# A change to a kernel

A Trainium2 kernel in raw Bass. Each change is traced through the code before it is run; then its result is given, and at the end why.

## The inputs

From the reference program:

~~~python
kernel_name = 'mk_decoder_preln_d2_seqx_r4_43e170'
~~~

The reference program's inputs, by name, type and shape:

~~~text
x: float32 [16, 112, 256]
ctx_1024: float32 [16, 375, 256]
mask_Bx1x1xS2_ik0: int32 [16, 1, 1, 375]
L0_attn_Wq: float32 [256, 1024]
L0_attn_bq: float32 [1024]
L0_attn_Wk: float32 [256, 1024]
L0_attn_bk: float32 [1024]
L0_attn_Wv: float32 [256, 1024]
L0_attn_bv: float32 [1024]
L0_attn_Wo: float32 [1024, 256]
L0_attn_bo: float32 [256]
L0_xattn_W_out: float32 [256, 256]
L0_ffn_n1_w: float32 [256]
L0_ffn_n2_w: float32 [256]
L0_ffn_wq: float32 [256, 256]
L0_ffn_wk: float32 [256, 256]
L0_ffn_wv: float32 [256, 256]
L0_ffn_wo: float32 [256, 256]
L0_ffn_qn_w: float32 [16]
L0_ffn_kn_w: float32 [16]
L0_ffn_gate_w: float32 [4, 256]
L0_ffn_e0_up: float32 [512, 256]
L0_ffn_e0_down: float32 [256, 512]
L0_ffn_e1_w1: float32 [512, 256]
L0_ffn_e1_w2: float32 [512, 256]
L0_ffn_e1_down: float32 [256, 512]
L0_ffn_e2_l1: float32 [512, 256]
L0_ffn_e2_l2: float32 [512, 512]
L0_ffn_e2_l3: float32 [512, 512]
L0_ffn_e2_l4: float32 [256, 512]
L0_ffn_e3_down: float32 [256, 256]
L0_ffn_e3_up: float32 [512, 256]
L0_ffn_e3_out: float32 [256, 512]
L1_attn_W_dq: float32 [256, 64]
L1_attn_W_uq: float32 [64, 256]
L1_attn_W_dkv: float32 [256, 64]
L1_attn_W_uk: float32 [64, 256]
L1_attn_W_uv: float32 [64, 256]
L1_attn_W_o: float32 [256, 256]
L1_xattn_q_w: float32 [256, 256]
L1_xattn_q_b: float32 [256]
L1_xattn_k_w: float32 [256, 256]
L1_xattn_k_b: float32 [256]
L1_xattn_v_w: float32 [256, 256]
L1_xattn_v_b: float32 [256]
L1_xattn_o_w: float32 [256, 256]
L1_xattn_o_b: float32 [256]
L1_ffn_packed_weight: int32 [16384]
L1_ffn_weight_scale: float32 [1]
L1_ffn_bias: float32 [256]
~~~

## The kernel

This version passes the check below. Parts that the changes do not touch are left out, as marked.

~~~python
from contextlib import ExitStack
import numpy as np
import concourse.bass as bass
from concourse import mybir
F32 = mybir.dt.float32
BF16 = mybir.dt.bfloat16
I32 = mybir.dt.int32
F32R = mybir.dt.float32r
ALU = mybir.AluOpType
ACT = mybir.ActivationFunctionType
AX_X = mybir.AxisListType.X
P = 128
B, S, D = 16, 112, 256
H, HD = 16, 16
SC = 375
SCP = SC + SC % 2
KC, NKC = 125, 3
LD = 64
LW = H * LD
# ... lines 20 to 25 left out
QUAD = 4
QN = QUAD * S
BIG = 1e30
SLOT = 32
# ... lines 30 to 35 left out
C_ID = 0
C_TRI = C_ID + P
C_CAUSAL = C_TRI + S
C_BAND = C_CAUSAL + S
C_BM = C_BAND + S
# ... lines 41 to 47 stand in the diff
    r = np.arange(S)
    c[:S, C_TRI:C_TRI + S] = r[:, None] <= r[None, :]
    c[:S, C_CAUSAL:C_CAUSAL + S] = np.where(r[None, :] <= r[:, None], 0, -BIG)
    c[:S, C_BAND:C_BAND + S] = np.where((r[None, :] <= r[:, None]) & (r[None, :] >= r[:, None] - WINDOW), 0, -BIG)
    p = np.arange(P)
    c[:, C_BM:C_BM + 8] = p[:, None] // HD == np.arange(8)[None, :]
    half = HD // 2
    freqs = (1.0 / 10000.0 ** (np.arange(half, dtype=np.float32) / half)).astype(np.float32)
    ang = r.astype(np.float32)[:, None] * freqs[None, :]
    c[:S, C_COS:C_COS + HD] = np.tile(np.cos(ang), (1, 2))
# ... lines 58 to 63 stand in the diff
class Counter:
    def __init__(self, sem, base):
        self.sem, self.base = sem, base
    def at(self, value):
        return value + self.base if not isinstance(value, int) else max(value, 0) and value + self.base
def least(a, b):
    return min(a, b) if isinstance(a, int) else a
def batches(eng, body, ahead, behind=1, first=1):
    n = 6 if ahead == 1 else 5
    for b in range(-ahead, 2 * first + 1):
        body(b, b % 2, b // 2)
    with eng.Fori(first, n + 1) as i:
# ... lines 76 to 87 left out
def decoder_kernel(nc, T, out):
    ctx = ExitStack()
    with ctx:
        def sb(name, shape, dt=F32):
            return ctx.enter_context(nc.sbuf_tensor(name, shape, dt))
        def sems(prefix, names):
            return {n: Counter(ctx.enter_context(nc.semaphore(f"{prefix}_{n}")), 0) for n in names.split()}
        banks = ctx.enter_context(nc.psum_tensor("banks", [P, 8, 512], F32))
        pb = [banks[:, i, :] for i in range(8)]
        cst = sb("cst", [P, C_END])
        ident = cst[:, C_ID:C_ID + P]
        X = sb("X", [S, B * D])
# ... lines 100 to 112 left out
        def xb_(b, lo=0, hi=D):
            return X[:, bass.ds(b * D + lo, hi - lo)]
        def yb_(b, lo=0, hi=D):
            return Y[:, bass.ds(b * D + lo, hi - lo)]
        room = sb("room", [P, 4 * 2048 + 1024 + D])
        wq0, wk0, wv0 = (room[:, i * 2048:(i + 1) * 2048].rearrange("p (k n) -> p k n", k=KT) for i in range(3))
        wo0 = room[:, 3 * 2048:4 * 2048].rearrange("p (k n) -> p k n", k=LW // P)
        bv0 = room[0:S, 8192:8192 + LW]
        bo0 = room[0:S, 8192 + LW:8192 + LW + D]
# ... lines 122 to 140 left out
        mask_i = sb("mask_i", [B, SC], I32)
        mask_f = sb("mask_f", [B, SC])
        area = sb("area", [P, AREA])
        top = [0]
        def take(parts, n, pattern=None, **dims):
            a = area[0:parts, top[0]:top[0] + n]
            top[0] += n
            assert top[0] <= AREA
            return a.rearrange(pattern, **dims) if pattern else a
        mask_scratch = nc.dram_tensor("mask_scratch", (B, SC), F32, kind="Internal").ap()
        ld = sems("ld", "x0 x cst bias a0 a1 a2 a3 bo wx mask c1 c2 gate e0 e1 e2 e3 d4 e5 b5 f6 pk")
        pre = sems("pre", "masks bias1 pad scale m1 av rowbias scratch tern enc kn bx b6 cv")
        A = sems("A", "mv pc xn xb xt xte pg pj ex ph sg sm nd chain den nm ot oe wd xu")
        Bs = sems("B", "vr xq qs ue ut sg nb mt me mr st ex pv den nm ot oe kt ke cp0 cp1 cp2 cp3 cv0 cv1")
# ... lines 155 to 160 left out
        Ds = sems("D", "pc c ce")
# ... lines 162 to 186 left out
        def ln_apply(s, b, dst, n_pc, src_free):
# ... lines 188 to 190 left out
            return nc.vector.tensor_scalar(dst, xb_(b), mv[:, 0:1], rstd[:, 1:2], ALU.subtract, ALU.mult)
        def transposes(src, parts, n, dst):
            for k in range(n):
                last = nc.tensor.transpose(dst[:, k * parts:(k + 1) * parts], src[:, k * P:(k + 1) * P],
                                           ident[0:parts, 0:parts])
            return last
        def products(dst, lhs, rhs):
            for k, (a, w) in enumerate(zip(lhs, rhs)):
                last = nc.tensor.matmul(dst, a, w, start=(k == 0), stop=(k == len(lhs) - 1))
# ... lines 200 to 205 left out
        a_v = take(S, H * (LD + 1), "p (h e) -> p h e", h=H)
        a_at = take(S, H * S)
# ... lines 208 to 211 left out
        NUM = [(0, 6), (6, 12), (12, 16)]
        top[0] = 0
        b_u = take(P, 4 * S)
# ... lines 215 to 221 stand in the diff
        b_cv = [take(KC, NKC * H * 17, "p (c h e) -> p c h e", c=NKC, h=H)]
        low = [0]
        def beside_y(parts, n, pattern=None, **dims):
            a = Y_room[0:parts, low[0]:low[0] + n]
            low[0] += n
            assert low[0] <= B * D
            return a.rearrange(pattern, **dims) if pattern else a
        b_in = [beside_y(KC, NKC * D, "p (c n) -> p c n", c=NKC) for _ in range(2)]
        b_cv.append(beside_y(KC, NKC * H * 17, "p (c h e) -> p c h e", c=NKC, h=H))
# ... lines 231 to 238 stand in the diff
        c_sq = take(S, 2 * D)
        c_t2, c_z = take(S, 2 * D), take(S, 2 * D)
        c_qk = take(S, 2 * D)
        c_ss, c_r = take(S, 32), take(S, 32)
        c_qT = [take(P, KT * S, "p (k s) -> p k s", k=KT) for _ in range(2)]
        c_kT = take(P, KT * S, "p (k s) -> p k s", k=KT)
        c_kbd = [take(P, KT * 8 * S, "p (k j s) -> p k j s", k=KT, j=8) for _ in range(2)]
        c_v = [take(S, H * 17, "p (h e) -> p h e", h=H) for _ in range(2)]
        c_p, c_pT = (take(S, H * S) for _ in range(2))
        c_nb, c_rc = take(S, H), take(S, H)
# ... lines 249 to 251 left out
        c_cT = [take(P, S) for _ in range(2)]
        c_junk = take(S, D)
        knbm, qn4 = take(P, 8), take(P, 1)
        e_ctx = [c_h_ for c_h_ in (room[:, i * KT * S:(i + 1) * KT * S].rearrange("p (k s) -> p k s", k=KT) for i in range(2))]
        top[0] = 0
        m_xfT = take(P, KT * B * S, "p (k n) -> p k n", k=KT)
        g_xf = [take(S, D) for _ in range(2)]
# ... lines 259 to 263 left out
        m_g, m_s, m_u, m_t = (take(P, 2 * QN, "p (g n) -> p g n", g=2) for _ in range(4))
        m_h0, m_h1, m_ha, m_hb = (room[:, i * FT * QN:(i + 1) * FT * QN].rearrange("p (k n) -> p k n", k=FT) for i in range(4))
        m_hc = room[:, 4 * FT * QN:4 * FT * QN + KT * QN].rearrange("p (k n) -> p k n", k=KT)
        m_hd = take(P, FT * QN, "p (k n) -> p k n", k=FT)
        top[0] = 0
        f_xn = room[0:S, 1024:1024 + B * D]
        f_q = [take(S, D) for _ in range(2)]
        f_s, f_sc = take(S, 2 * B), take(S, B)
        f_xT = [take(P, S).bitcast(BF16).rearrange("p (k s) -> p k s", k=KT) for _ in range(2)]
        def wload(eng, dst, name, sem):
            src = T[name].rearrange("(k p) n -> p k n", p=P)
            eng.dma_start(dst, src).then_inc(sem.sem, 16)
        def bcast(eng, dst, name, sem, parts=S):
            eng.dma_start(dst, T[name].partition_broadcast(parts)).then_inc(sem.sem, 16)
        @block.sync
        def _(sp):
            x_rows, x_out = T["x"].rearrange("b s d -> s b d"), X[:, :].rearrange("s (b d) -> s b d", b=B)
            sp.dma_start(x_out[:, 0:2], x_rows[:, 0:2]).then_inc(ld["x0"].sem, 16)
            sp.dma_start(cst[:, :], T["consts"]).then_inc(ld["cst"].sem, 16)
            wload(sp, wq0, "Wq", ld["a0"])
            sp.dma_start(bqk0[:, 0:8], T["bq"]).then_inc(ld["bias"].sem, 16)
            sp.dma_start(bqk0[:, 8:16], T["bk"]).then_inc(ld["bias"].sem, 16)
# ... lines 286 to 291 left out
            sp.dma_start(mask_i[:, :], T["mask"]).then_inc(ld["mask"].sem, 16)
# ... lines 293 to 299 left out
            sp.dma_start(n12[:, :], T["n12"]).then_inc(ld["c2"].sem, 16)
            for i, n in enumerate(("qn", "kn")):
                for r in range(8):
                    sp.dma_start(qkn[HD * r:HD * r + HD, i:i + 1], T[n]).then_inc(ld["c2"].sem, 16)
            wload(sp, gate[:, :, :], "gate", ld["gate"])
            sp.wait_ge(pre["scratch"].sem, 16)
# ... lines 306 to 312 stand in the diff
            def values(b, u):
                src = T["ctx"][bass.ds(b, 1)].rearrange("o (c p) n -> (o p) c n", p=KC)
                sp.dma_start(b_in[u], src).then_inc(Bs[f"cv{u}"].sem, 16)
            for n in range(2):
                values(n, n)
            sp.wait_ge(pre["bx"].sem, 1)
            for n in range(4):
                context(n, n)
# ... lines 321 to 328 stand in the diff
                if on(b + 1) and on(b - 1):
                    sp.wait_ge(Bs["vr"].sem, Bs["vr"].at(b))
                    values(b + 1, (w + 1) % 2)
            by_four(sp, ctx_loads, 0, 1)
            for name, dst, sem in (("e0_up", up0, "e0"), ("e0_down", dn0, "e0"), ("l1", l1, "e2"),
# ... lines 334 to 336 left out
                wload(sp, dst[:, :, :], name, ld[sem])
# ... lines 338 to 340 left out
            sp.dma_start(wuqk[0:64, 0, :], T["W_uq"]).then_inc(ld["d4"].sem, 16)
            sp.dma_start(wuqk[64:128, 1, :], T["W_uk"]).then_inc(ld["d4"].sem, 16)
            sp.dma_start(wuv[64:128, :], T["W_uv"]).then_inc(ld["d4"].sem, 16)
# ... lines 344 to 346 left out
            for name, dst in (("q_w", wq5), ("k_w", wk5), ("v_w", wv5), ("o_w", wo5)):
                wload(sp, dst, name, ld["e5"])
            for i, name in enumerate(("q_b", "k_b", "v_b", "o_b")):
                bcast(sp, b5[:, i, :], name, ld["b5"])
            sp.dma_start(packed[:, :, :], T["packed"].rearrange("(k p) o -> p k o", p=P)).then_inc(ld["pk"].sem, 16)
            bcast(sp, wscale[:, :], "wscale", ld["f6"])
            bcast(sp, b6[:, :], "bias", ld["f6"])
            def window_loads(b, u, half):
# ... lines 355 to 358 left out
                src = T["ctxT"][bass.ds(b, 1), :, 0:S].rearrange("o (k p) s -> (o p) k s", p=P)
                sp.dma_start(e_ctx[u], src).then_inc(Es[f"k{u}"].sem, 16)
            batches(sp, window_loads, 1)
            def stores(b, u, half):
# ... lines 363 to 365 left out
                sp.dma_start(out[bass.ds(b, 1)].rearrange("o s d -> (o s) d"), xb_(b)).then_inc(Fs["st"].sem, 16)
# ... lines 367 to 369 left out
        def _(pe):
            T3 = nc.tensor
            def phase_a(b, u, half):
# ... lines 373 to 396 left out
                def scores(x):
# ... lines 398 to 400 left out
                    for j in range(4):
                        m = 4 * x + j
                        for e in range(2):
                            r = LD * e
                            last = T3.matmul(pb[2 + e][0:S, j * S:(j + 1) * S], a_k[r:r + LD, m * S:(m + 1) * S],
# ... lines 406 to 423 left out
                if on(b):
                    pe.wait_ge(A["nm"].sem, A["nm"].at(3 * b))
                    pe.wait_ge(A["pj"].sem, A["pj"].at(6 * b + 6))
                    for h in range(H):
# ... lines 428 to 431 left out
                        last = T3.matmul(pb[4 + n][0:S, o:o + LD + 1], a_at[:, h * S:(h + 1) * S], a_v[:, h, :],
# ... lines 433 to 435 left out
            pe.wait_ge(ld["cst"].sem, 16)
            batches(pe, phase_a, 1)
            def phase_b(b, w, quarter):
                if on(b - 2):
                    weighted(b - 2, 0, w % 2)
                if on(b):
                    scores_b(b, 0, w, quarter)
                if on(b - 1):
                    pe.wait_ge(Bs["nb"].sem, Bs["nb"].at(8 * b))
# ... lines 445 to 451 stand in the diff
                if on(b - 3):
                    pe.wait_ge(Bs["nm"].sem, Bs["nm"].at(b - 2))
                    pe.wait_ge(Bs["me"].sem, Bs["me"].at(least(b, B)))
                    transposes(b_o, S, KT, pb[7]).then_inc(Bs["ot"].sem, 1)
# ... lines 456 to 467 left out
                if on(b + 1):
                    pe.wait_ge(Bs["xn"].sem, Bs["xn"].at(b + 2))
                    pe.wait_ge(Bs["xu"].sem, Bs["xu"].at(b - 2))
                    if isinstance(b, int) and b < 3:
                        pe.wait_ge(Bs["me"].sem, Bs["me"].at(b))
                        pe.wait_ge(Bs["ke"].sem, 1)
                    for k in range(QUAD):
                        last = T3.transpose(pb[7][:, k * S:(k + 1) * S], b_xs[:, k * P:(k + 1) * P], ident[0:S, 0:S])
# ... lines 476 to 487 left out
                if on(b - 2):
                    pe.wait_ge(Bs["ue"].sem, Bs["ue"].at(b - 1))
                    pe.wait_ge(Bs["qs"].sem, Bs["qs"].at(least(b + 2, B)))
                    if isinstance(b, int) and b + 1 >= B:
                        pe.wait_ge(Bs["xu"].sem, Bs["xu"].at(b - 2))
                        pe.wait_ge(Bs["me"].sem, Bs["me"].at(min(b, B)))
                    for t in range(4):
                        last = T3.transpose(pb[7][0:S, t * P:(t + 1) * P], b_u[:, t * S:(t + 1) * S], ident)
# ... lines 496 to 498 left out
            def scores_b(b, k, w, quarter):
                if k == 0:
                    pe.wait_ge(Bs[f"cp{w}"].sem, Bs[f"cp{w}"].at(16 * 5 * (quarter + 1)))
                    pe.wait_ge(Bs["qs"].sem, Bs["qs"].at(b + 1))
                for r in range(4):
# ... lines 504 to 522 stand in the diff
                pe.wait_ge(Bs["ex"].sem, Bs["ex"].at(6 * b + 3 * (g + 1)))
                if t == 0:
                    pe.wait_ge(Bs["ue"].sem, Bs["ue"].at(b))
                    pe.wait_ge(Bs["vr"].sem, Bs["vr"].at(b + 1))
                    if isinstance(b, int) and b == 0:
                        pe.wait_ge(pre["b6"].sem, 1)
                for c in range(NKC):
                    for j in range(4):
                        n = 2 * (t % 2) + j // 2
                        last = T3.matmul(pb[6][32 * j:32 * j + 17, t * S:(t + 1) * S], b_cv[v][:, c, 4 * t + j, :],
# ... lines 533 to 537 left out
            for c in range(NKC):
                last = T3.transpose(pb[7][0:KC, c * B:(c + 1) * B], mask_f[:, c * KC:(c + 1) * KC], ident[0:B, 0:B])
            last.then_inc(Bs["kt"].sem, 1)
            by_four(pe, phase_b, 1, 3)
            def attention(s, mask, project_qk, project_v, qk_read, to_columns, w_out, dst_out, col_g=2):
                def body(b, u, half):
                    for g in range(5):
                        if g < 4 and on(b):
# ... lines 546 to 551 left out
                            T3.matmul(pb[2 + g % 2][0:S, 0:4 * S], c_qT[u][:, k, :],
                                      c_kbd[u][:, k, j:j + 4, :].rearrange("p j s -> p (j s)"),
                                      start=True, stop=False)
                            T3.matmul(pb[2 + g % 2][0:S, 0:4 * S], ident_b[:, :], mask,
                                      start=False, stop=True).then_inc(s["sg"].sem, 1)
                        if g < 4 and on(b - 1):
# ... lines 558 to 562 left out
                            for j in range(4):
                                h = 4 * g + j
                                last = T3.transpose(pb[4 + g % 2][0:S, j * S:(j + 1) * S],
                                                    c_p[:, h * S:(h + 1) * S], ident[0:S, 0:S])
                            last.then_inc(s["tp"].sem, 1)
                        if g > 0 and on(b - 1):
# ... lines 569 to 575 left out
                            for j in range(4):
                                h = 4 * v + j
                                last = T3.matmul(pb[6][32 * j:32 * j + 17, v * S:(v + 1) * S], c_v[1 - u][:, h, :],
# ... lines 579 to 581 left out
                        if g == 0 and on(b - 2):
# ... lines 583 to 585 left out
                            for t in range(4):
                                last = T3.transpose(pb[7][0:S, t * P:(t + 1) * P], c_u[:, t * S:(t + 1) * S], ident)
# ... lines 588 to 633 left out
            def gate_of(i):
                pe.wait_ge(G["xte"].sem, G["xte"].at(QUAD * (i + 1)))
                if i > 1:
                    pe.wait_ge(G["ls"].sem, G["ls"].at(i - 1))
                products(pb[6 + i % 2][0:4, 0:QN], [gate[:, k, :] for k in range(KT)],
                         [m_xfT[:, k, i * QN:(i + 1) * QN] for k in range(KT)]).then_inc(G["lt"].sem, 1)
            def logits():
                pe.wait_ge(G["ls"].sem, G["ls"].at(B // QUAD))
# ... lines 642 to 656 left out
            def phase_m(i, first):
                use = [0]
                def up(w, m, src, kn, ready):
# ... lines 660 to 665 left out
                    products(pb[n % 4][:, 0:QN], [w[:, k, m * P:(m + 1) * P] for k in range(kn)],
                             [src(k) for k in range(kn)]).then_inc(M["up"].sem, 1)
                    if first:
                        beside(n)
                def xf(k):
                    return m_xfT[:, k, bass.ds(i * QN, QN)]
                def down(w, hsrc, e, ready):
                    for sem, v in ready:
                        pe.wait_ge(sem.sem, sem.at(v))
                    for j in range(QUAD):
                        n = e * QUAD + j
                        if not first or n >= 4:
# ... lines 678 to 703 left out
            pe.wait_ge(G["xte"].sem, G["xte"].at(QUAD))
            phase_m(0, True)
            with pe.Fori(1, B // QUAD) as i:
# ... lines 707 to 712 left out
            def d_columns(b, u):
                pe.wait_ge(Ds["ce"].sem, Ds["ce"].at(b + 1))
                pe.wait_ge(Ds["qe"].sem, Ds["qe"].at(b))
                for n in range(4):
                    last = T3.matmul(pb[7][:, n * S:(n + 1) * S], wuqk[:, n // 2, (n % 2) * P:(n % 2 + 1) * P],
# ... lines 718 to 748 left out
        def _(pool):
            g_ = nc.gpsimd
            for i, v in enumerate((-0.5, 1e-5, RMS_EPS, 1.0 / HD, 1.0 / D)):
                g_.memset(kcol[:, i, :], v).then_inc(pre["scale"].sem, 1)
            g_.memset(b_cv[0][:, :, :, HD:HD + 1], 1.0).then_inc(pre["pad"].sem, 1)
            pool.wait_ge(pre["scale"].sem, 5)
            pool.wait_ge(ld["cst"].sem, 16)
            g_.memset(wuqk[:, :, :], 0.0).then_inc(pre["pad"].sem, 1)
            pool.wait_ge(pre["pad"].sem, 2)
            g_.memset(wuv[:, :], 0.0).then_inc(pre["pad"].sem, 1)
            def spread_values(b, u, half):
                pool.wait_ge(Bs[f"cv{u}"].sem, Bs[f"cv{u}"].at(16 * (half + 1)))
                pool.wait_ge(Bs["pv"].sem, Bs["pv"].at(2 * (b - 1)))
                heads = b_in[u].rearrange("p c (h e) -> p c h e", h=H)
                zero = cst[0:KC, C_LT:C_LT + 1].unsqueeze(1).unsqueeze(2).to_broadcast([KC, NKC, H, HD])
                g_.tensor_tensor(b_bias[u], b_mt[:, bass.ds(b * NKC, NKC)],
                                 cst[0:KC, C_LT:C_LT + 1].to_broadcast([KC, NKC]), ALU.add)
                g_.tensor_tensor(b_cv[u][:, :, :, 0:HD], heads, zero, ALU.add).then_inc(Bs["vr"].sem, 1)
            def phase_a(b, u, half):
                if on(b + 1):
                    ln_rstd(A, b + 1, 2)
                    pool.wait_ge(A["xn"].sem, A["xn"].at(b + 2))
                    pool.wait_ge(ld["bo"].sem, 16)
                    g_.tensor_tensor(xb_(b + 1), xb_(b + 1), bo0, ALU.add).then_inc(A["xb"].sem, 1)
# ... lines 773 to 778 stand in the diff
            batches(pool, phase_a, 1)
            def phase_b(b, u, half):
                if on(b - 1):
                    spread_values(b - 1, 1 - u, half - 1 + u)
# ... lines 783 to 786 left out
            def keys(s, b, v, kbm):
                pool.wait_ge(s["qe"].sem, s["qe"].at(b + 1))
                for k in range(KT):
                    g_.tensor_tensor(c_kbd[v][:, k, :, :], c_kT[:, k, :].unsqueeze(1).to_broadcast([P, 8, S]),
                                     kbm.unsqueeze(2).to_broadcast([P, 8, S]), ALU.mult).then_inc(s["kb"].sem, 1)
            def phase_c(b, u, half):
                if on(b + 3):
# ... lines 794 to 796 left out
                    g_.tensor_tensor(rstd[:, 2:3], rstd[:, 1:2], rstd[:, 1:2], ALU.mult).then_inc(Cs["pc"].sem, 1)
                    pool.wait_ge(Cs["pc"].sem, Cs["pc"].at(6 * n + 3))
                    g_.tensor_tensor(rstd[:, 3:4], rstd[:, 2:3], mv[:, 1:2], ALU.mult).then_inc(Cs["pc"].sem, 1)
                    pool.wait_ge(Cs["pc"].sem, Cs["pc"].at(6 * n + 4))
                    g_.tensor_tensor(rstd[:, 4:5], rstd[:, 3:4], kcol[:, 2, 0:1], ALU.add).then_inc(Cs["pc"].sem, 1)
                    pool.wait_ge(Cs["pc"].sem, Cs["pc"].at(6 * n + 5))
                    g_.tensor_tensor(rstd[:, 5:6], rstd[:, 4:5], kcol[:, 0, 0:1], ALU.pow).then_inc(Cs["pc"].sem, 1)
                if on(b + 1):
                    keys(Cs, b + 1, 1 - u, knbm)
                if on(b + 2):
# ... lines 807 to 809 left out
                    g_.tensor_tensor(c_r, c_ss, kcol[:, 2, :], ALU.add).then_inc(Cs["rc"].sem, 1)
                    pool.wait_ge(Cs["rc"].sem, Cs["rc"].at(n + 1))
                    g_.tensor_tensor(c_r, c_r, kcol[:, 0, :], ALU.pow).then_inc(Cs["r"].sem, 1)
            pool.wait_ge(Bs["xu"].sem, Bs["xu"].at(B))
            g_.memset(c_v[0][:, :, HD:HD + 1], 1.0)
            g_.memset(c_v[1][:, :, HD:HD + 1], 1.0).then_inc(pre["cv"].sem, 1)
# ... lines 816 to 820 left out
            g_.tensor_tensor(sums, sums, kcol[:, 4, 0:B], ALU.mult).then_inc(G["pc"].sem, 1)
            pool.wait_ge(G["pc"].sem, G["pc"].at(1))
            g_.tensor_tensor(sums, sums, kcol[:, 2, 0:B], ALU.add).then_inc(G["pc"].sem, 1)
            pool.wait_ge(G["pc"].sem, G["pc"].at(2))
            g_.tensor_tensor(factors, sums, kcol[:, 0, 0:B], ALU.pow).then_inc(G["pc"].sem, 1)
            def phase_g(b, u, half):
                g_.tensor_tensor(xb_(b), xb_(b), yb_(b), ALU.add).then_inc(G["xy"].sem, 1)
            pool.wait_ge(Cs["xu"].sem, Cs["xu"].at(B))
            batches(pool, phase_g, 0, 0)
            def normalise(s, bias):
                def body(b, u, half):
                    if bias is not None and on(b - 4):
                        n = b - 4
                        pool.wait_ge(Fs["mv"].sem, Fs["mv"].at(n + 1))
                        g_.tensor_tensor(rstd_f[:, 0:1], mv_f[:, 1:2], kcol[:, 1, 0:1], ALU.add).then_inc(Fs["pc"].sem, 1)
                        pool.wait_ge(Fs["pc"].sem, Fs["pc"].at(2 * n + 1))
                        g_.tensor_tensor(rstd_f[:, 1:2], rstd_f[:, 0:1], kcol[:, 0, 0:1], ALU.pow).then_inc(Fs["pc"].sem, 1)
                    if bias is not None and on(b - 5):
                        pool.wait_ge(Fs["xn"].sem, Fs["xn"].at(b - 4))
                        pool.wait_ge(ld["f6"].sem, 32)
                        g_.tensor_tensor(xb_(b - 5), xb_(b - 5), b6[:, :], ALU.add).then_inc(Fs["xb"].sem, 1)
                    if on(b + 3):
                        n = b + 3
                        ln_rstd(s, n, 2)
                        if bias is not None:
                            pool.wait_ge(s["xn"].sem, s["xn"].at(n + 1))
                            pool.wait_ge(ld["b5"].sem, 64)
                            g_.tensor_tensor(xb_(n), xb_(n), bias, ALU.add).then_inc(s["xb"].sem, 1)
                    if on(b + 1):
                        keys(s, b + 1, 1 - u, cst[:, C_BM:C_BM + 8])
                    if bias is not None and on(b + 2):
# ... lines 852 to 854 left out
                        g_.tensor_tensor(c_qk, c_sq, c_t2, ALU.add).then_inc(s["qkn"].sem, 1)
                return body
            pool.wait_ge(M["acc"].sem, M["acc"].at(64))
            g_.memset(c_v[0][:, :, HD:HD + 1], 1.0)
            g_.memset(c_v[1][:, :, HD:HD + 1], 1.0).then_inc(pre["cv"].sem, 1)
# ... lines 860 to 865 left out
        def _(act):
            a_ = nc.scalar
            def phase_a(b, u, half):
                if on(b):
                    for g in range(4):
                        act.wait_ge(A["pj"].sem, A["pj"].at(6 * b + g + 1))
                        act.wait_ge(A["ph"].sem, A["ph"].at(4 * b + g - 1))
                        a_.activation(a_e[:, g % 2, :], a_z[:, g % 2, :], ACT.Exp, bias=minus_one[:, :]).then_inc(A["ex"].sem, 1)
                if on(b - 1):
                    for g in range(2):
                        act.wait_ge(A["ot"].sem, A["ot"].at(2 * (b - 1) + g + 1))
                        a_.activation(a_oT[:, g * 4 * S:(g + 1) * 4 * S], pb[2 + g][:, 0:4 * S], ACT.Copy).then_inc(A["oe"].sem, 1)
                if on(b + 1):
                    act.wait_ge(A["xt"].sem, A["xt"].at(b + 2))
                    a_.activation(a_xnT.rearrange("p k s -> p (k s)"), pb[7][:, 0:KT * S], ACT.Copy).then_inc(A["xte"].sem, 1)
            act.wait_ge(pre["m1"].sem, 2)
            batches(act, phase_a, 1)
# ... lines 883 to 890 stand in the diff
                    act.wait_ge(Bs["ot"].sem, Bs["ot"].at(b - 2))
                    act.wait_ge(Bs["wd"].sem, Bs["wd"].at(b - 3))
                    a_.activation(b_oT, pb[7][:, 0:KT * S], ACT.Copy).then_inc(Bs["oe"].sem, 1)
                if on(b - 2):
                    weights(b - 2, 5, w % 2)
                if on(b - 1):
                    weights(b - 1, 0, 1 - w % 2)
# ... lines 898 to 904 stand in the diff
                    act.wait_ge(Bs["pv"].sem, Bs["pv"].at(2 * (b - 1)))
                    act.wait_ge(Bs["ut"].sem, Bs["ut"].at(b - 2))
                    a_.activation(b_u, pb[6][:, 0:4 * S], ACT.Copy).then_inc(Bs["ue"].sem, 1)
                if on(b - 1):
                    weights(b - 1, 2, 1 - w % 2)
                    weights(b - 1, 3, 1 - w % 2)
            def weights(b, n, v):
# ... lines 912 to 916 left out
                a_.activation(b_pT[g][:, c, :, :], banks[0:KC, 4:6, 0:QN], ACT.Exp,
                              bias=b_bias[v][:, c:c + 1]).then_inc(Bs["ex"].sem, 1)
            act.wait_ge(Bs["kt"].sem, 1)
            a_.activation(b_mt.rearrange("p (b c) -> p c b", c=NKC), pb[7][0:KC, 0:NKC * B].rearrange("p (c b) -> p c b", c=NKC),
                          ACT.Copy).then_inc(Bs["ke"].sem, 1)
            act.wait_ge(Bs["ke"].sem, 1)
            by_four(act, phase_b, 1, 3)
            def attention(s, head, columns, xt_scale, tail=None, col_g=2):
                def body(b, u, half):
                    for g in range(4):
                        if g % 2 and on(b - 1):
                            act.wait_ge(s["tp"].sem, s["tp"].at(4 * b + g - 3))
                            a_.activation(c_pT[:, g * 4 * S:(g + 1) * 4 * S], pb[5][0:S, 0:4 * S],
                                          ACT.Copy).then_inc(s["tea"].sem, 1)
                        if on(b):
                            act.wait_ge(s["nb"].sem, s["nb"].at(4 * b + g + 1))
                            act.wait_ge(s["tp"].sem, s["tp"].at(4 * b + g - 3))
                            for j in range(4):
                                h = 4 * g + j
                                last = a_.activation(c_p[:, h * S:(h + 1) * S], pb[2 + g % 2][0:S, j * S:(j + 1) * S], ACT.Exp,
                                                     bias=c_nb[:, h:h + 1])
                            last.then_inc(s["ex"].sem, 1)
                        if g == 1 and on(b + 2):
                            act.wait_ge(s["xt"].sem, s["xt"].at(b + 3))
                            act.wait_ge(s["v"].sem, s["v"].at(b + 1))
                            for k in range(KT):
                                f = xt_scale[:, k:k + 1] if xt_scale is not None else 1.0
                                last = a_.activation(c_xnT[u][:, k, :], pb[1][:, k * S:(k + 1) * S], ACT.Copy, scale=f)
                            last.then_inc(s["xte"].sem, 1)
                        if g == 1 and on(b - 2):
                            act.wait_ge(s["ot"].sem, s["ot"].at(b - 1))
                            act.wait_ge(s["wd"].sem, s["wd"].at(b - 2))
                            a_.activation(c_oT.rearrange("p k s -> p (k s)"), pb[7][:, 0:KT * S],
                                          ACT.Copy).then_inc(s["oe"].sem, 1)
                        if g == col_g and on(b + 1):
                            act.wait_ge(s["t7"].sem, s["t7"].at(b + 2))
                            act.wait_ge(s["kb"].sem, s["kb"].at(2 * b + 2))
                            a_.activation(c_qT[1 - u].rearrange("p k s -> p (k s)"), pb[7][:, 0:KT * S], ACT.Copy,
                                          scale=columns)
                            a_.activation(c_kT.rearrange("p k s -> p (k s)"), pb[7][:, KT * S:2 * KT * S],
                                          ACT.Copy).then_inc(s["qe"].sem, 1)
                    if on(b + 2) and head is not None:
                        head(b + 2, u)
                    if on(b - 1):
                        act.wait_ge(s["pv"].sem, s["pv"].at(b))
                        act.wait_ge(s["ut"].sem, s["ut"].at(b - 1))
                        a_.activation(c_u, pb[6][:, 0:4 * S], ACT.Copy).then_inc(s["ue"].sem, 1)
# ... lines 964 to 966 left out
            def c_square(b, u):
                act.wait_ge(Cs["qk"].sem, Cs["qk"].at(b + 1))
                act.wait_ge(Cs["ss"].sem, Cs["ss"].at(b))
                a_.activation(c_sq, pb[0][0:S, :], ACT.Square, scale=HD ** -0.5).then_inc(Cs["sq"].sem, 1)
# ... lines 971 to 973 left out
            def c_rms(b):
                act.wait_ge(Cs["xu"].sem, Cs["xu"].at(b + 1))
                act.wait_ge(G["sq"].sem, G["sq"].at(b))
                a_.activation(c_junk, yb_(b), ACT.Square, accum_out=rms[:, bass.ds(b, 1)]).then_inc(G["sq"].sem, 1)
            attention(Cs, c_square, qn4, n12[:, 0:2], c_rms, 3)
            def phase_g(b, u, half):
                act.wait_ge(G["xt"].sem, G["xt"].at(b + 1))
                for k in range(KT):
                    last = a_.activation(m_xfT[:, k, bass.ds(b * S, S)], pb[4 + u][:, k * S:(k + 1) * S], ACT.Copy,
                                         scale=n12[:, 2 + k:3 + k])
                last.then_inc(G["xte"].sem, 1)
            act.wait_ge(Cs["xu"].sem, Cs["xu"].at(B))
            for b in range(QUAD):
                phase_g(b, b % 2, 0)
            def beside(n):
                if n < 12:
                    phase_g(4 + n, n % 2, 0)
                elif n < 16:
                    i = n - 12
                    act.wait_ge(G["lt"].sem, G["lt"].at(i + 1))
                    a_.activation(g_lt[:, i * QN:(i + 1) * QN], pb[6 + i % 2][0:4, 0:QN], ACT.Copy).then_inc(G["ls"].sem, 1)
                elif n == 18:
                    act.wait_ge(G["lg"].sem, G["lg"].at(1))
                    a_.activation(g_lg, pb[4][0:S, 0:4 * B], ACT.Copy).then_inc(G["le"].sem, 1)
                elif n == 20:
                    act.wait_ge(G["wt"].sem, G["wt"].at(1))
                    a_.activation(g_b2, g_a, ACT.Exp).then_inc(G["wt"].sem, 1)
            def phase_m(i, first):
# ... lines 1002 to 1005 left out
                for n, (what, dst, m) in enumerate(plan):
                    src = pb[n % 4][:, 0:QN]
                    act.wait_ge(M["up"].sem, M["up"].at(UPS * i + n + 1))
                    if what == "gelu":
                        a_.activation(dst[:, m, :], src, ACT.Gelu).then_inc(M["ev"].sem, 1)
                    elif what == "gate":
                        act.wait_ge(M["h1"].sem, M["h1"].at(4 * i + m - 1))
                        a_.activation(m_s[:, m % 2, :], src, ACT.Tanh, scale=0.5)
                        a_.activation(m_g[:, m % 2, :], src, ACT.Copy).then_inc(M["ev"].sem, 1)
                    else:
                        a_.activation(m_u[:, m % 2, :], src, ACT.Copy).then_inc(M["ev"].sem, 1)
# ... lines 1017 to 1021 left out
            def d_latent(b, u):
                act.wait_ge(Ds["c"].sem, Ds["c"].at(b + 1))
                act.wait_ge(Ds["v"].sem, Ds["v"].at(b - 1))
                a_.activation(c_cT[u], pb[0][:, 0:S], ACT.Copy).then_inc(Ds["ce"].sem, 1)
# ... lines 1026 to 1037 left out
        def _(dve):
# ... lines 1039 to 1048 left out
            def phase_a(b, u, half):
                def masked(g):
                    tri = cst[0:S, C_TRI:C_TRI + S].unsqueeze(1).to_broadcast([S, 4, S])
# ... lines 1052 to 1066 left out
                if on(b):
# ... lines 1068 to 1074 left out
                    def phi_of(g):
                        dve.wait_ge(A["ex"].sem, A["ex"].at(4 * b + g + 1))
                        dst = (a_q if g < 2 else a_k)[:, (g % 2) * 4 * S:(g % 2 + 1) * 4 * S]
                        v_.scalar_tensor_tensor(dst, a_e[:, g % 2, :], 1.0, a_z[:, g % 2, :], ALU.min,
# ... lines 1079 to 1085 left out
                    if isinstance(b, int) and b == 0:
                        dve.wait_ge(ld["cst"].sem, 16)
# ... lines 1088 to 1098 left out
                if isinstance(b, int) and b == 0:
                    v_.tensor_copy(ident_b[:, :], cst[0:S, C_ID:C_ID + S])
                    for i, c in enumerate((C_CAUSAL, C_BAND)):
                        last = v_.tensor_copy(masks_b[:, i, :].rearrange("q (j s) -> q j s", j=4),
                                              cst[0:S, c:c + S].unsqueeze(1).to_broadcast([S, 4, S]))
# ... lines 1104 to 1131 left out
            def phase_b(b, u, half):
                if on(b - 3):
                    dve.wait_ge(Bs["ut"].sem, Bs["ut"].at(b - 2))
                    normalise(Bs, b - 3, pb[7][0:S, :].rearrange("s (h e) -> s h e", e=32), b_rc, b_o)
                if on(b):
                    highest(b, 0, u)
                    highest(b, 1, u)
                if on(b + 1):
                    dve.wait_ge(Bs["pc"].sem, Bs["pc"].at(2 * b + 4))
                    dve.wait_ge(Bs["xq"].sem, Bs["xq"].at(b + 1))
# ... lines 1142 to 1148 stand in the diff
                if on(b):
                    highest(b, 2, u)
                if on(b - 3):
                    dve.wait_ge(Bs["wd"].sem, Bs["wd"].at(b - 2))
# ... lines 1153 to 1159 left out
                    highest(b, 6, u)
                    highest(b, 7, u)
            def highest(b, n, u):
                k, a = divmod(n, 2)
# ... lines 1164 to 1170 stand in the diff
                dve.wait_ge(s["den"].sem, s["den"].at(b + 1))
                v_.tensor_tensor(o.rearrange("s (h e) -> s h e", e=HD), acc[:, :, 0:HD],
                                 rc.unsqueeze(2).to_broadcast([S, H, HD]), ALU.mult).then_inc(s["nm"].sem, 1)
            dve.wait_ge(A["xu"].sem, A["xu"].at(B))
# ... lines 1175 to 1186 left out
            def attention(s, ln_of, v_in, before, between, residual, first=1, follow=None, col_g=2):
                def body(b, u, half):
                    for g in range(4):
                        if on(b):
                            dve.wait_ge(s["sg"].sem, s["sg"].at(4 * b + g + 1))
                            v_.tensor_reduce(c_nb[:, 4 * g:4 * g + 4],
                                             pb[2 + g % 2][0:S, 0:4 * S].rearrange("q (j s) -> q j s", j=4),
                                             AX_X, ALU.max, negate=True).then_inc(s["nb"].sem, 1)
# ... lines 1195 to 1216 left out
                batches(dve, body, 3, 2, first)
            def plain_v(s):
                def f(b, u):
                    dve.wait_ge(s["v"].sem, s["v"].at(b + 1))
                    v_.tensor_copy(c_v[u][:, :, 0:HD], pb[1][0:S, 0:D].rearrange("s (h e) -> s h e", h=H)).then_inc(s["ve"].sem, 1)
# ... lines 1222 to 1224 left out
            def c_sums(b):
                dve.wait_ge(Cs["sq"].sem, Cs["sq"].at(b + 1))
                dve.wait_ge(Cs["r"].sem, Cs["r"].at(b))
                v_.tensor_reduce(c_ss, c_sq.rearrange("s (h e) -> s h e", e=HD), AX_X, ALU.add).then_inc(Cs["ss"].sem, 1)
            def c_scaled(b):
                dve.wait_ge(Cs["r"].sem, Cs["r"].at(b + 1))
                v_.tensor_tensor(c_qk.rearrange("s (h e) -> s h e", e=HD), pb[0][0:S, :].rearrange("s (h e) -> s h e", e=HD),
                                 c_r.unsqueeze(2).to_broadcast([S, 32, HD]), ALU.mult).then_inc(Cs["qkn"].sem, 1)
# ... lines 1233 to 1240 left out
            v_.tensor_scalar(qn4, qkn[:, 0:1], HD ** -0.5, None, ALU.mult)
            v_.tensor_scalar(knbm, cst[:, C_BM:C_BM + 8], qkn[:, 1:2], None, ALU.mult).then_inc(pre["kn"].sem, 1)
            attention(Cs, c_ln, plain_v(Cs), c_sums, c_scaled, c_residual, col_g=3)
            def phase_g(b, u, half):
                dve.wait_ge(G["xt"].sem, G["xt"].at(b - 1))
                v_.tensor_scalar(g_xf[u], yb_(b), rms[:, bass.ds(B + b, 1)], None, ALU.mult).then_inc(G["xf"].sem, 1)
# ... lines 1247 to 1254 left out
            def weights():
# ... lines 1256 to 1258 left out
                step(v_.tensor_reduce(g_red, lg3, AX_X, ALU.max))
                v_.tensor_tensor(a3, lg3, g_red.unsqueeze(2).to_broadcast([S, B, 4]), ALU.subtract).then_inc(G["wt"].sem, 1)
                dve.wait_ge(G["wt"].sem, G["wt"].at(2))
                step(v_.tensor_reduce(g_red, p3, AX_X, ALU.add))
# ... lines 1263 to 1267 left out
                lt = cst[0:S, C_LT:C_LT + 16].rearrange("s (e f) -> s e f", e=4).unsqueeze(1).to_broadcast([S, B, 4, 4])
# ... lines 1269 to 1272 left out
                step(v_.tensor_reduce(g_b2, g_cmp.rearrange("s (n f) -> s n f", f=4), AX_X, ALU.add))
# ... lines 1274 to 1315 left out
            def e_v(b, u):
                dve.wait_ge(Es["v"].sem, Es["v"].at(b + 1))
                v_.tensor_tensor(c_v[u][:, :, 0:HD], pb[1][0:S, 0:D].rearrange("s (h e) -> s h e", h=H),
                                 b5[:, 2, :].rearrange("s (h e) -> s h e", h=H), ALU.add).then_inc(Es["ve"].sem, 1)
# ... lines 1320 to 1427 left out
~~~

## The check

Each version is built for the chip and then run in the instruction-level simulator with its race detector on. The run must end, and the outputs must be finite and agree with the reference within bounds. A version can fail by a data race, a semaphore race, a deadlock, NaN or inf, wrong values, a read of memory that it has not written, or a refusal by the build. The simulator fills memory that was never written with NaN and refuses most reads of bytes that still belong to an earlier tile.

## Change 1, to the kernel above

~~~diff
--- before.py
+++ after.py
@@ -41,7 +41,8 @@
 C_COS = C_BM + 8
 C_SIN = C_COS + HD
 C_LT = C_SIN + HD
-C_END = C_LT + 16
+C_HALF = C_LT + 16
+C_END = C_HALF + 2
 def constants():
     c = np.zeros((P, C_END), np.float32)
     c[:, C_ID:C_ID + P] = np.eye(P, dtype=np.float32)
@@ -58,6 +59,7 @@
     c[:S, C_SIN:C_SIN + HD] = np.concatenate([-np.sin(ang), np.sin(ang)], 1)
     e = np.arange(4)
     c[:, C_LT:C_LT + 16] = (e[None, :] < e[:, None]).reshape(1, 16)
+    c[:, C_HALF:C_HALF + 2] = ((p[:, None] // SLOT) % 2 == np.arange(2)[None, :]) * D ** -0.5
     return c
 def on(b):
     return not isinstance(b, int) or 0 <= b < B
@@ -215,7 +217,7 @@
         b_o = take(S, D)
         b_oT = take(P, KT * S)
         b_pT = [take(KC, 2 * NKC * QN, "p (c e n) -> p c e n", c=NKC, e=2) for _ in range(2)]
-        b_q = [take(P, QN) for _ in range(2)]
+        b_q = [room[:, 2 * i * QN:2 * (i + 1) * QN].rearrange("p (g n) -> p g n", g=2) for i in range(4)]
         assert top[0] <= B_OWN
         top[0] = B_OWN
         b_ctx = [take(P, QUAD * SCP, "p (k s) -> p k s", k=QUAD) for _ in range(4)]
@@ -231,8 +233,7 @@
         b_xs = beside_y(S, H * SLOT)
         b_mt = beside_y(KC, B * NKC)
         b_bias = [beside_y(KC, NKC) for _ in range(2)]
-        b_nb, b_rc, b_nt = [beside_y(S, H) for _ in range(2)], beside_y(S, H), beside_y(H, S)
-        b_q = [beside_y(P, QN) for _ in range(2)] + b_q
+        b_nb, b_rc, b_nt = [beside_y(S, 2 * H) for _ in range(2)], beside_y(S, H), beside_y(2 * H, S)
         top[0] = 0
         c_h = take(S, D)
         c_xnT = [take(P, KT * S, "p (k s) -> p k s", k=KT) for _ in range(2)]
@@ -306,7 +307,7 @@
             def context(b, w):
                 cp = Bs[f"cp{w}"].sem
                 for r in range(4):
-                    src = T["ctxT"][bass.ds(b, 1)].rearrange("o (a k c i) s -> a c (o i) k s", a=2, k=QUAD, c=2)[r // 2, r % 2]
+                    src = T["ctxT"][bass.ds(b, 1)].rearrange("o (a k c i) s -> a c (o i) k s", a=2, k=QUAD, c=2)[r % 2, r // 2]
                     sp.dma_start(b_ctx[w][SLOT * r:SLOT * r + HD, :, 0:SC], src).then_inc(cp, 16)
                 src = mask_scratch[bass.ds(b, 1)].unsqueeze(1).to_broadcast([1, 4 * QUAD, SC])
                 sp.dma_start(b_ctx[w][HD + 1:P:SLOT, :, 0:SC], src).then_inc(cp, 16)
@@ -321,8 +322,9 @@
             def ctx_loads(b, w, quarter):
                 if on(b - 1):
                     sp.wait_ge(Bs["me"].sem, Bs["me"].at(b))
-                    sp.dma_start(b_q[(w - 1) % 4][HD:P:SLOT, :].rearrange("r (k s) -> r k s", k=QUAD),
-                                 b_nt).then_inc(Bs["mr"].sem, 16)
+                    for g in range(2):
+                        rows = b_q[(w - 1) % 4][:, g, :].rearrange("(e r) n -> e r n", e=2)[:, SLOT * g + HD:SLOT * g + HD + 2, :]
+                        sp.dma_start(rows, b_nt[H * g:H * (g + 1), :]).then_inc(Bs["mr"].sem, 16)
                 if on(b + 2) and on(b - 2):
                     sp.wait_ge(Bs["st"].sem, Bs["st"].at(6 * (b - 1)))
                     context(b + 2, (w + 2) % 4)
@@ -445,7 +447,7 @@
                     pe.wait_ge(Bs["nm"].sem, Bs["nm"].at(b - 2))
                     if isinstance(b, int) and b < 3:
                         pe.wait_ge(Bs["qs"].sem, Bs["qs"].at(b + 1))
-                    T3.transpose(pb[7][0:H, 0:S], b_nb[(w - 1) % 2], ident[0:S, 0:S]).then_inc(Bs["mt"].sem, 1)
+                    T3.transpose(pb[7][0:2 * H, 0:S], b_nb[(w - 1) % 2], ident[0:S, 0:S]).then_inc(Bs["mt"].sem, 1)
                 if on(b - 2):
                     turned(b - 2, 4, (w - 2) % 4)
                     weighted(b - 2, 1, w % 2)
@@ -504,19 +506,19 @@
                     if r % 2 == 0:
                         pe.wait_ge(Bs["nb"].sem, Bs["nb"].at(8 * b + 2 * k - 1 + r // 2))
                     o = SLOT * r
-                    last = T3.matmul(pb[r][0:S, 0:SC], b_q[w][o:o + HD + 2, k * S:(k + 1) * S], b_ctx[w][o:o + HD + 2, k, 0:SC],
+                    last = T3.matmul(pb[r][0:S, 0:SC], b_q[w][o:o + HD + 2, r % 2, k * S:(k + 1) * S], b_ctx[w][o:o + HD + 2, k, 0:SC],
                                      start=True, stop=True)
                 last.then_inc(Bs["sg"].sem, 1)
             def turned(b, n, w):
                 g, c = divmod(n, NKC)
                 if n == 0:
-                    pe.wait_ge(Bs["mr"].sem, Bs["mr"].at(16 * (b + 1)))
+                    pe.wait_ge(Bs["mr"].sem, Bs["mr"].at(32 * (b + 1)))
                 pe.wait_ge(Bs["ex"].sem, Bs["ex"].at(6 * b + n))
                 for k in range(QUAD):
                     for e in range(2):
-                        o = SLOT * (2 * g + e)
-                        last = T3.matmul(pb[4 + e][0:KC, k * S:(k + 1) * S], b_ctx[w][o:o + HD + 1, k, c * KC:(c + 1) * KC],
-                                         b_q[w][o:o + HD + 1, k * S:(k + 1) * S], start=True, stop=True)
+                        o = 2 * SLOT * e
+                        last = T3.matmul(pb[4 + e][0:KC, k * S:(k + 1) * S], b_ctx[w][o:o + 2 * SLOT, k, c * KC:(c + 1) * KC],
+                                         b_q[w][o:o + 2 * SLOT, g, k * S:(k + 1) * S], start=True, stop=True)
                 last.then_inc(Bs["st"].sem, 1)
             def weighted(b, t, v):
                 g = t // 2
@@ -773,6 +775,8 @@
                 if isinstance(b, int) and b == 0:
                     g_.memset(area[:, B_OWN:B_OWN + 4 * QUAD * SCP], 1.0).then_inc(pre["bx"].sem, 1)
                     g_.memset(b_cv[1][:, :, :, HD:HD + 1], 1.0)
+                    for t in b_nb:
+                        g_.memset(t, 0.0)
                     g_.memset(b_xs[:, :], 0.0).then_inc(pre["bx"].sem, 1)
                     pool.wait_ge(pre["bx"].sem, 2)
                     g_.memset(b_xs.rearrange("s (h c) -> s h c", h=H)[:, :, HD + 1:HD + 2], 16.0).then_inc(pre["bx"].sem, 1)
@@ -883,8 +887,8 @@
             def phase_b(b, w, quarter):
                 if on(b - 1):
                     act.wait_ge(Bs["mt"].sem, Bs["mt"].at(b))
-                    act.wait_ge(Bs["mr"].sem, Bs["mr"].at(16 * (b - 1)))
-                    a_.activation(b_nt, pb[7][0:H, 0:S], ACT.Copy).then_inc(Bs["me"].sem, 1)
+                    act.wait_ge(Bs["mr"].sem, Bs["mr"].at(32 * (b - 1)))
+                    a_.activation(b_nt, pb[7][0:2 * H, 0:S], ACT.Copy).then_inc(Bs["me"].sem, 1)
                 if on(b - 2):
                     weights(b - 2, 4, w % 2)
                 if on(b - 3):
@@ -898,7 +902,10 @@
                 if on(b + 1):
                     act.wait_ge(Bs["xq"].sem, Bs["xq"].at(b + 2))
                     act.wait_ge(Bs["st"].sem, Bs["st"].at(6 * (b - 2)))
-                    a_.activation(b_q[(w + 1) % 4], pb[7][:, 0:QN], ACT.Copy, scale=D ** -0.5).then_inc(Bs["qs"].sem, 1)
+                    for g in range(2):
+                        last = a_.activation(b_q[(w + 1) % 4][:, g, :], pb[7][:, 0:QN], ACT.Copy,
+                                             scale=cst[:, C_HALF + g:C_HALF + g + 1])
+                    last.then_inc(Bs["qs"].sem, 1)
                 if on(b - 1):
                     weights(b - 1, 1, 1 - w % 2)
                 if on(b - 2):
@@ -1142,7 +1149,7 @@
                     if isinstance(b, int) and b == -1:
                         dve.wait_ge(pre["bx"].sem, 3)
                     for a in range(2):
-                        dst = b_xs.rearrange("s (k a c e) -> s a k c e", k=QUAD, a=2, c=2)[:, a, :, :, 0:HD]
+                        dst = b_xs.rearrange("s (k c a e) -> s a k c e", k=QUAD, a=2, c=2)[:, a, :, :, 0:HD]
                         src = xb_(b + 1, a * P, (a + 1) * P).rearrange("s (k c e) -> s k c e", k=QUAD, c=2)
                         last = v_.tensor_scalar(dst, src, mv[:, 0:1], rstd[:, 1:2], ALU.subtract, ALU.mult)
                     last.then_inc(Bs["xn"].sem, 1)
@@ -1164,7 +1171,7 @@
                 dve.wait_ge(Bs["sg"].sem, Bs["sg"].at(4 * b + k + 1))
                 if n == 0:
                     dve.wait_ge(Bs["mt"].sem, Bs["mt"].at(b - 1))
-                v_.tensor_reduce(b_nb[u][:, 8 * a + k:8 * a + k + 5:4], banks[0:S, 2 * a:2 * a + 2, 0:SC], AX_X, ALU.max,
+                v_.tensor_reduce(b_nb[u][:, 8 * a + k:8 * a + k + H + 1:H], banks[0:S, 2 * a:2 * a + 2, 0:SC], AX_X, ALU.max,
                                  negate=True).then_inc(Bs["nb"].sem, 1)
             def normalise(s, b, acc, rc, o):
                 v_.reciprocal(rc.unsqueeze(2), acc[:, :, HD:HD + 1]).then_inc(s["den"].sem, 1)
~~~

### Trace

1. Hunks in order.
- `C_HALF`, `C_END`: two more `cst` columns.
- `constants()` fills them with 1/16 where `(p // 32) % 2 == g`, else 0.
- `b_q` becomes four [128, 2, 448] views of `room`, columns 0 to 3584.
- `b_nb` becomes [112, 32], `b_nt` [32, 112]; the old `b_q` halves leave `area` and `Y_room`.
- `context`: slot r takes `[r % 2, r // 2]`.
- `ctx_loads`: two DMAs into rows HD and HD+1, `mr` +32 per batch.
- The PE maxima transpose widens to 32 rows of bank 7.
- `scores_b` selects `r % 2`; `turned` contracts 64 rows and waits `mr` 32(b+1).
- Pool zeroes `b_nb`.
- ACT copies 32 rows and waits `mr` 32(b-1).
- ACT writes `b_q` twice with pointer scales.
- DVE reorders `b_xs` to (k c a e).
- DVE `highest` writes columns 8a+k and 8a+k+16.

2. Do slots and heads still agree? `b_xs` in order (k c a e) puts a head in slot r = 2c + a. The context load uses a = r % 2, c = r // 2, which is the same map. The head is 8a + 2k + c. In `turned`, g selects a and e selects c, so bank 4+e still holds head 8g + 2k + e. `weighted` keeps `4 * t + j` with `g = t // 2`; t=1, j=3 is head 7, so g=0, k=3, e=1. The mapping is consistent.

3. Does a 64-row contraction add foreign terms? For e=1, g=0 the rows are 64 to 127, slots 2 and 3. `C_HALF + 0` is 1/16 in slot 2 and 0 in slot 3, so slot 3 contributes zero times finite context. Rows 18 to 31 of the live slot hold q = 0, since `b_xs` is zeroed there, against the 1.0 memset over all `b_ctx` rows. Mask -1e20 times 0 is also finite zero. Row HD+1 of the live slot is 16/16 = 1 for the scores, so `turned` would count the mask unless the second DMA row replaces it with zero.

4. Are the DMA contents right? `highest` n = 2k + a writes columns 8a+k (even slot) and 8a+k+16 (odd slot); the largest is 8+3+16 = 27, within 32. The slice end `+ H + 1` with step 16 gives exactly two columns. For g, source rows 16g + 8e + 4r + k, flattened as (e, r, k, s), match the destination [2, 2, 448]: r=0 gets the negated maxima, r=1 gets columns 16g+4 to 16g+7 and 16g+12 to 16g+15, which only `g_.memset(t, 0.0)` writes. Both sides have 1792 elements; the old pair [4, 4, 112] against [16, 112] differed in shape in the same way.

5. Is the destination pattern legal? `rearrange("(e r) n -> e r n", e=2)[:, 32g+16:32g+18, :]` has partition steps in dim 0 (64 rows) and dim 1 (one row). The Trainium skill's DMA page says such an SBUF pattern builds and runs on the chip, but the later step stays inside dim 0's partition. The r=0 rows, partitions 16 and 80 or 48 and 112, would land correctly. The r=1 zeros would fall 9472 elements further along, past `room`. Row HD+1 would then stay 1 and the mask would be added twice, which leaves masked weights at zero and unmasked ones unchanged. The stray zeros would hit whatever follows `room`, in lines left out. If the access is taken by flat partition indexing, it lands exactly as intended. The printed lines do not say which reading the check applies, so this remains the open risk.

6. Can `mr` be met early? Each batch adds 32. ACT waits 32(b-1) before rewriting `b_nt` for b-1, so batches 0 to b-2 have landed. SP issues the next pair after `me` at b, hence after that wait. For b=1 ACT waits 0; for b=2 it waits 32; `turned(0)` waits 32; the last waits 512. No increment from a later batch can fill an earlier count.

7. Does a row DMA overwrite q while scores still read it? The transpose of `b_nb` waits `nb` 8b, all eight reductions of batch b-1, each after its `sg`. `me` follows `mt`, and the DMA follows `me`. All score reads of row HD+1 are therefore over.

8. Is a `b_q` slot reused early? ACT at b writes slot (b+1) % 4, last used by b-3. It waits `st` 6(b-2), all six `turned` groups of batches 0 to b-3. At b=3 this is 6, covering batch 0. The increment sits on the second activation; ScalarE's queue is strict FIFO, so `qs` follows both writes.

9. Does `room` still hold phase A weights? Columns 0 to 3584 cover `wq0` and part of `wk0`. The first ACT write waits `xq`, from PE transposes after phase A; TensorE matmuls complete in program order. The DVE writes behind `xn` start after `A["xu"]` at 16.

10. Are the `b_nb` bytes written before the first read? The memsets precede the `b_xs` memset that increments `bx`, and each Q7 core takes instructions in order. DVE waits `bx` 3 at b = -1, before the first `highest`, so its writes follow the zeros. `Y_room` loses 896 columns and gains 32.

11. Engine rules: 64-row operands start at partition 0 or 64 and write banks 4 and 5 separately. The two row tiles never share a bank. The pointer scale [128, 1] is the form `n12` already supplies. PE waited for `ld["cst"]` before `xq`, which orders ACT's read of `cst`. The 32-row copy reads just what the widened transpose wrote.

12. Weighing: slots, counts and lifetimes close on printed lines. The riskiest new access is the two-row destination of step 5. Its values close if dim 1 is taken as partitions, with the zeros from the `b_nb` memset closing the mask row; taken as the chip does, only neighbours of `room` suffer, most likely as wrong values or a race. No other fault appears, so a pass is narrowly the likelier outcome.

Verdict before the run: it passes the check (chance of passing: 55 in 100).

### Result

The version was refused by the build.

~~~text
AssertionError: Cannot rearrange SBTensorHandle or PSumTensorHandle across different partitions
  line 279, in decoder_kernel: @block.sync
  line 334, in _: by_four(sp, ctx_loads, 0, 1)
  line 84, in by_four: body(b, b % 4, b // 4)
  line 326, in ctx_loads: rows = b_q[(w - 1) % 4][:, g, :].rearrange("(e r) n -> e r n", e=2)[:, SLOT * g + HD:SLOT * g + HD + 2, :]
~~~

## Trying a fix

Step 5 singled out this pattern but expected it to build. The message names the `rows` line of `ctx_loads`: `rearrange("(e r) n -> e r n", e=2)` splits the partition dimension of `b_q`, an SBUF tensor. A repair needs one DMA per pair of adjacent rows, with the `mr` counts raised to match.

~~~diff
--- before.py
+++ after.py
@@ -324,6 +324,9 @@
                     sp.wait_ge(Bs["me"].sem, Bs["me"].at(b))
                     for g in range(2):
-                        rows = b_q[(w - 1) % 4][:, g, :].rearrange("(e r) n -> e r n", e=2)[:, SLOT * g + HD:SLOT * g + HD + 2, :]
-                        sp.dma_start(rows, b_nt[H * g:H * (g + 1), :]).then_inc(Bs["mr"].sem, 16)
+                        for e in range(2):
+                            o = SLOT * (2 * e + g) + HD
+                            n = H * g + 8 * e
+                            sp.dma_start(b_q[(w - 1) % 4][o:o + 2, g, :].rearrange("r (k s) -> r k s", k=QUAD),
+                                         b_nt[n:n + 8, :]).then_inc(Bs["mr"].sem, 16)
                 if on(b + 2) and on(b - 2):
                     sp.wait_ge(Bs["st"].sem, Bs["st"].at(6 * (b - 1)))
@@ -513,5 +516,5 @@
                 g, c = divmod(n, NKC)
                 if n == 0:
-                    pe.wait_ge(Bs["mr"].sem, Bs["mr"].at(32 * (b + 1)))
+                    pe.wait_ge(Bs["mr"].sem, Bs["mr"].at(64 * (b + 1)))
                 pe.wait_ge(Bs["ex"].sem, Bs["ex"].at(6 * b + n))
                 for k in range(QUAD):
@@ -888,5 +891,5 @@
                 if on(b - 1):
                     act.wait_ge(Bs["mt"].sem, Bs["mt"].at(b))
-                    act.wait_ge(Bs["mr"].sem, Bs["mr"].at(32 * (b - 1)))
+                    act.wait_ge(Bs["mr"].sem, Bs["mr"].at(64 * (b - 1)))
                     a_.activation(b_nt, pb[7][0:2 * H, 0:S], ACT.Copy).then_inc(Bs["me"].sem, 1)
                 if on(b - 2):
~~~

Each destination is two adjacent partitions by 4 by 112, and each source is eight rows by 112: 896 elements on both sides, the form of the old DMA. Only dim 0 walks partitions. Four DMAs add 64 per batch, so both waits rise together and the total reaches 1024. The remaining risk is an overlap in `room` with a tenant in left-out lines, or a left-out wait on `mr`. A pass is the likelier outcome. Chance of passing: 73 in 100.

The patched version passed the check.

The run confirms that rows 16 and 17, and likewise 48 and 49, 80 and 81, 112 and 113, can be written as adjacent pairs, with 64 per batch on `mr`; the patched version was not run on a chip. The patch cures the fault for the check and gives up the change's two DMAs per batch for four. "A repair needs one DMA per pair" is too strict: strided slices like `HD:P:SLOT` also keep partitions in dim 0.

## Why change 1 failed

The rule that decides is the builder's own, stated by its assertion: a `rearrange` of an `SBTensorHandle` or `PSumTensorHandle`, such as this raw Bass kernel's tensors, may not split its partition dim. It applies to the `rearrange` itself, before any DMA is issued. The replaced line, `b_q[(w - 1) % 4][HD:P:SLOT, :].rearrange("r (k s) -> r k s", k=QUAD)`, was protected because it chose its partitions by a slice and split only the free dim.

On a chip. The build refuses this version, so no program exists and nothing reaches a chip.

The trace in hindsight. Step 5 went wrong. It quoted the right line, asked "Is the destination pattern legal?", and saw "partition steps in dim 0 (64 rows) and dim 1 (one row)". It then weighed only how the access would be addressed, and ended with "The printed lines do not say which reading the check applies". That the builder would accept the pattern was assumed.

The Trainium skill's SBUF page says that an operand's partitions come from dim 0 alone. Its DMA page lists an SBUF-side pattern whose later dim steps partitions as a fault that "Builds and runs", but this `rearrange` meets an assertion of the builder first.

Step 12 repeated the error: it called the two-row destination "The riskiest new access", weighed it only by the two readings of dim 1, left out a refusal by the build, and forecast a pass. Its judgement that no other fault appears was borne out for the check by the patched version, which kept the rest of the change.

To carry over. When a change reshapes a view of an SBUF or PSUM tensor, as a DMA's source or destination or as an engine's operand, check whether any `rearrange` splits dim 0 of the tensor: here the builder refused that outright, while a slice of partitions with only free dims split was accepted.
